# A change to a kernel

A Trainium2 kernel in raw Bass. Each change is traced through the code before it is run; then its result is given, and at the end why.

## The inputs

The reference program's inputs, by name, type and shape:

~~~text
x: float32 [6250, 256]
src: int32 [106250]
dst: int32 [106250]
edge_attr_16: float32 [106250, 16]
edge_attr_4: float32 [106250, 4]
edge_attr_64: float32 [106250, 64]
L0_gnn_W_up0: float32 [64, 64]
L0_gnn_W_up1: float32 [64, 64]
L0_gnn_M1: float32 [16, 64]
L0_gnn_M2: float32 [64, 64]
L0_gnn_M3: float32 [64, 64]
L0_gnn_M4: float32 [64, 256]
L0_gnn_W_lin0: float32 [64, 64]
L0_gnn_W_lin1: float32 [64, 64]
L0_gnn_Wsc0: float32 [64, 64]
L0_gnn_Wsc1: float32 [64, 64]
L0_gnn_Wc0: float32 [64, 5]
L0_gnn_Wc1: float32 [64, 4]
L0_gnn_WB0: float32 [64, 64]
L0_gnn_WB1: float32 [64, 64]
L0_gnn_gamma0: float32 [64]
L0_gnn_beta0: float32 [64]
L0_gnn_gamma1: float32 [64]
L1_gnn_W_src: float32 [256, 256]
L1_gnn_gamma: float32 [256]
L1_gnn_beta: float32 [256]
L2_gnn_W: float32 [256, 256]
L2_gnn_W_e: float32 [64, 256]
L2_gnn_att_src: float32 [8, 32]
L2_gnn_att_dst: float32 [8, 32]
L2_gnn_att_edge: float32 [8, 32]
L2_gnn_bias: float32 [256]
L2_gnn_gamma: float32 [256]
L2_gnn_beta: float32 [256]
L3_gnn_W: float32 [256, 256]
L3_gnn_att_src: float32 [8, 32]
L3_gnn_att_dst: float32 [8, 32]
L3_gnn_bias: float32 [256]
L3_gnn_gamma: float32 [256]
L3_gnn_beta: float32 [256]
~~~

## The kernel

This version passes the check below. Parts that the changes do not touch are left out, as marked.

~~~python
from contextlib import ExitStack
import numpy as np
import concourse.bass as bass
from concourse import mybir
F32 = mybir.dt.float32
BF16 = mybir.dt.bfloat16
I32 = mybir.dt.int32
ALU = mybir.AluOpType
ACT = mybir.ActivationFunctionType
AX = mybir.AxisListType
DVE = mybir.EngineType.DVE
PE = mybir.EngineType.PE
# ... lines 13 to 34 left out
U = 16
NB = ST // U
U2 = 8
NB2 = ST // U2
# ... lines 39 to 42 left out
LW = 4 * P + 1
HD = 2 * H * (U + 1) + P + 1
# ... lines 45 to 47 left out
    def inc(self, ins, by=1):
# ... lines 49 to 55 left out
def scope(nc, sems, gathers=()):
    es = ExitStack()
    got = {s: es.enter_context(nc.semaphore(s)) for s in sems}
    def clear():
        ids = sorted(h.num for h in got.values())
        start = ids[0]
        for a, b in zip(ids, ids[1:] + [None]):
            if b != a + 1:
                nc.all_engine_barrier(sems_to_clear=range(start, a + 1))
                start = b
    es.callback(clear)
    return es, got | dict(gathers)
# ... lines 68 to 88 left out
def skewed(eng, times, ahead, behind):
    ahead(0, 0, 0)
    for t in range(1, 4):
        ahead(t, t % 2, t // 2)
        behind(t - 1, (t - 1) % 2, (t - 1) // 2)
    with eng.Fori(2, times // 2) as i:
        ahead(i * 2, 0, i)
        behind(i * 2 - 1, 1, i - 1)
        ahead(i * 2 + 1, 1, i)
        behind(i * 2, 0, i)
    behind(times - 1, 1, times // 2 - 1)
# ... lines 100 to 105 left out
def later(i):
    return not isinstance(i, int) or i > 0
def known(eng, value):
    return value if isinstance(value, int) else eng.lower_val(value)
def reach(eng, sem, value):
    if not isinstance(value, int) or value > 0:
        eng.wait_ge(sem, value)
# ... lines 113 to 118 left out
class Projection:
    names = ["w", "fold", "st", "ag", "ep", "sq", "rc", "h", "tr", "ht", "mm", "o", "st0", "st1", "kp", "sum", "sc"]
    def __init__(self, nc, k, tag, s, es, outputs, width, split=False, att=None, self_score=False):
        self.nc, self.k, self.outputs, self.split, self.att, self.self_score = nc, k, outputs, split, att, self_score
        self.S = {n: s[tag + n] for n in self.names}
        def sb(name, shape):
            return es.enter_context(nc.sbuf_tensor(tag + name, shape, F32))
# ... lines 126 to 140 left out
        self.psT = es.enter_context(nc.psum_tensor(tag + "psT", [P, 2, 512], F32))
        self.psO = es.enter_context(nc.psum_tensor(tag + "psO", [P, 2, 512], F32))
# ... lines 143 to 150 left out
        nc, S, b = self.nc, self.S, t % 2
# ... lines 152 to 164 left out
        nc, S, k, at = self.nc, self.S, self.k, slice(t * G, (t + 1) * G)
# ... lines 166 to 171 left out
        nc, S, k = self.nc, self.S, self.k
# ... lines 173 to 193 left out
        to, of = self.hT[:, n % 2, :, :].rearrange("p q c -> p (q c)"), self.psT[:, n % 2, 0:2 * P]
# ... lines 195 to 211 left out
        nc, S, t = self.nc, self.S, n // G
# ... lines 213 to 234 left out
        nc, S, w = self.nc, self.S, self.w
# ... lines 236 to 268 left out
def prepare(nc, k, load_weights):
    names = ["ld", "pd", "fill", "pool", "lf", "cnt", "c", "tile", "step", "gx", "gs", "f", "tr", "ev", "mt", "me", "ms",
             "ml", "nx", "pn", "sc", "sl", "st", "hd", "v", "ct", "cv", "pa", "xl", "xt", "tl", "fx"]
    soft = ["gd", "gr"] + [n + str(b) for n in "ge" for b in range(3)]
    es, s = scope(nc, ["prep_" + n for n in names] + ["p0" + n for n in Projection.names],
                  [("prep_" + n, k.gathered.pop()) for n in soft])
    with es:
        S = {n: s["prep_" + n] for n in names + soft}
        def sb(name, shape, dt=F32):
            return es.enter_context(nc.sbuf_tensor("prep_" + name, shape, dt))
# ... lines 279 to 318 left out
        by = sb("by", [NB, 5, U])
# ... lines 320 to 329 left out
        ps = [es.enter_context(nc.psum_tensor(f"prep_ps{i}", [P, 512], F32)) for i in range(4)]
        pj = Projection(nc, k, "p0", s, es, [(k.table, 0, D), (k.skip, D, D)], 2 * D, split=True)
        block = es.enter_context(nc.Block())
        @block.sync
        def _(sp):
# ... lines 335 to 365 left out
            for a in range(3):
                sp.dma_start(by[:, a, :], k.meta[1 + a, 0:ST].rearrange("(b u) -> b u", u=U)).then_inc(S["hd"], 16)
            sp.dma_start(lastp[1:NB, :], k.meta[2, 0:ST].rearrange("(b u) -> b u", u=U)[0:NB - 1, U - 1:U],
                         allow_slow_non_contiguous=True).then_inc(S["hd"], 16)
# ... lines 370 to 374 left out
            for a in (3, 4):
                sp.dma_start(by[:, a, :], k.meta[1 + a, 0:ST].rearrange("(b u) -> b u", u=U)).then_inc(S["hd"], 16)
# ... lines 377 to 483 left out
        def _(v):
# ... lines 485 to 555 left out
            v.sem_inc(S["mt"], 1)
# ... lines 557 to 587 left out
            v.sem_inc(S["mt"], 1)
# ... lines 589 to 591 left out
            K = U + 1
            nc.vector.memset(heads[:, 0:2 * H * K], LOW).then_inc(S["ct"], 1)
            v.wait_ge(S["hd"], 16 * 6)
# ... lines 595 to 606 left out
            v.sem_inc(S["ct"], 1)
# ... lines 608 to 614 left out
def project(nc, k, tag, load_weights, weight_loads, outputs, width, att=None, self_score=False):
    es, s = scope(nc, [tag + n for n in Projection.names])
    with es:
        pj = Projection(nc, k, tag, s, es, outputs, width, att=att, self_score=self_score)
        S = pj.S
        block = es.enter_context(nc.Block())
# ... lines 621 to 665 left out
def aggregate(nc, k, tag, w_e, att_edge):
    names = ["idx0", "idx1", "idx2", "idx3", "sel", "off", "ha", "hb", "acc", "cl", "go", "deg", "w", "wz", "v",
             "lf0", "lf1", "lf2", "lf3", "fe", "ev", "es0", "es1", "es2", "es3"]
    es, s = scope(nc, [tag + n for n in names], [(tag + n, k.gathered.pop()) for n in ("gat0", "gat1", "gat2", "gat3")])
    with es:
        S = {n: s[tag + n] for n in names + ["gat0", "gat1", "gat2", "gat3"]}
        def sb(name, shape, dt=F32):
            return es.enter_context(nc.sbuf_tensor(tag + name, shape, dt))
        def pt(name, shape):
            return es.enter_context(nc.psum_tensor(tag + name, shape, F32))
        W = D + 2
        Q = U2 // 2
        HALF = W // 2
        NF = (ET + EU - 1) // EU
        idx = [sb(f"idx{b}", [P, U2], I32) for b in range(4)]
        rows = [sb(f"rows{b}", [P, U2, W]) for b in range(4)]
        sel = [sb(f"sel{b}", [P, U2, P]) for b in range(4)]
        f = [sb(f"f{b}", [P, EU, C]) for b in range(4)]
        fT = sb("fT", [P, 4, EU // 2 * P])
        res = sb("res", [2 * H, 4, EU // 2, P])
        we = sb("we", [P, D])
        av = sb("av", [P, D])
        fold = sb("fold", [P, H])
        V = sb("V", [P, 2 * H])
        psA = pt("psA", [P, 2, 3, 512])
        psF = pt("psF", [P, 512])
        psS = pt("psS", [2 * H, 512])
        block = es.enter_context(nc.Block())
        f_sem, e_sem = [S[f"lf{b}"] for b in range(4)], [S[f"es{b}"] for b in range(4)]
        i_sem, r_sem = [S[f"idx{b}"] for b in range(4)], [S[f"gat{b}"] for b in range(4)]
        per = 16 * U2
        AGE = 4
        def eras(eng, body):
            for t in range(AGE):
                body(t, t, 0, True)
            with eng.Fori(1, (NF - 1) // AGE) as i:
                for c in range(AGE):
                    body(i * AGE + c, c, i, True)
            for t in range((NF - 1) // AGE * AGE, NB2):
                body(t, t % AGE, t // AGE, t < NF)
        def turns(c, i):
            return i * (AGE // 4) + c // 4
        @block.sync
        def _(sp):
            for o in (0, 1):
                sp.dma_start(we[o * C:(o + 1) * C, :], w_e).then_inc(S["w"], 16)
            sp.dma_start(av[:, :], att_edge.rearrange("h c -> (h c)").partition_broadcast(P)).then_inc(S["w"], 16)
            def load(t, c, i, left):
                b, n = c % 4, turns(c, i)
                if later(n):
                    sp.wait_ge(r_sem[b], n * per)
                sp.dma_start(idx[b][:, :], k.src_of[:, ds(t * U2, U2)]).then_inc(i_sem[b], 16)
                if left and later(n):
                    sp.wait_ge(S["ha"], t - 3)
                if left and not (isinstance(t, int) and t == NF - 1):
                    sp.dma_start(f[b][:, :, :], tiles(k.attr[ds(t * (EU * P), EU * P), :])).then_inc(f_sem[b], 16)
                elif left:
                    whole = FT - t * EU
                    sp.dma_start(f[b][:, 0:whole, :], tiles(k.attr[t * EU * P:FT * P, :])).then_inc(f_sem[b], 16)
                    sp.dma_start(f[b][0:LE, whole, :], k.attr[FT * P:E, :]).then_inc(f_sem[b], 16)
# ... lines 726 to 731 stand in the diff
                for u in range(U2):
                    if u % Q == 0:
# ... lines 734 to 739 stand in the diff
            eras(g, gather)
        @block.tensor
        def _(pe):
            def turn(t, b, n):
                pe.wait_ge(f_sem[b], n * 16 + (32 if isinstance(t, int) and t == NF - 1 else 16))
                reach(pe, S["fe"], t)
                for j in range(EU // 2):
                    nc.tensor.transpose(psF[:, j * P:(j + 1) * P],
                                        f[b][:, 2 * j:2 * j + 2, :].rearrange("p u f -> p (u f)"), k.ident[:, :])
            def attribute(t, b):
                pe.wait_ge(S["fe"], t + 1)
                reach(pe, S["ev"], t)
                return nc.tensor.matmul(psS[:, :], V[:, :], fT[:, b, :], start=True, stop=True)
            def sums(t, b, half):
                reach(pe, S["acc"], t * U2 + Q * (half - 1))
                to = psA[:, half]
                for n in range(Q):
                    u = half * Q + n
                    if n == 3:
                        ins = nc.tensor.matmul(to[:, 2, 0:W], sel[b][:, u, :], rows[b][:, u, :], start=True, stop=True)
                        continue
                    for o in range(2):
                        ins = nc.tensor.matmul(to[:, o, n * HALF:(n + 1) * HALF], sel[b][:, u, :],
                                               rows[b][:, u, o * HALF:(o + 1) * HALF], start=True, stop=True)
                return ins
            def multiply(t, c, i, left):
                b, n = c % 4, turns(c, i)
                if left:
                    turn(t, b, n)
                pe.wait_ge(S["sel"], t + 1)
                pe.wait_ge(r_sem[b], n * per + per)
                sums(t, b, 0).then_inc(S["ha"], 1)
                ins = sums(t, b, 1)
                if not isinstance(t, int) or 1 <= t <= NF:
                    ins = attribute(t - 1, (b - 1) % 4)
                ins.then_inc(S["hb"], 1)
            pe.wait_ge(S["cl"], 4)
            pe.wait_ge(S["v"], 3)
            eras(pe, multiply)
        @block.scalar
        def _(a):
            def leave(t, b, n):
                a.wait_ge(S["ha"], t + 1)
                reach(a, S["hb"], t - 2)
                nc.scalar.activation(fT[:, b, :], psF[:, :], ACT.Copy).then_inc(S["fe"], 1)
            def result(t, b, n):
                a.wait_ge(S["hb"], t + 2)
                if later(n):
                    a.wait_ge(e_sem[b], n * 16)
                nc.scalar.activation(res[:, b, :, :].rearrange("p n e -> p (n e)"), psS[:, :], ACT.Copy
                                     ).then_inc(S["ev"], 1)
                a.wait_ge(S["ev"], t + 1)
                a.dma_start(k.edge_tab[ds(t * EU, EU), :].rearrange("(n r) (h e) -> (r h) n e", r=2, h=H),
                            res[:, b, :, :]).then_inc(e_sem[b], 16)
            def one_hot(t, b):
                reach(a, S["hb"], t - 3)
                for u in range(U2):
                    ins = nc.scalar.activation(sel[b][:, u, :], k.iota[:, :], ACT.Abs, bias=k.dst_in[:, ds(t * U2 + u, 1)],
# ... lines 798 to 802 left out
            def body(t, c, i, left):
                if left:
                    leave(t, c % 4, turns(c, i))
                if not (isinstance(t, int) and t >= NB2 - 2):
                    one_hot(t + 2, (c + 2) % 4)
                if not isinstance(t, int) or 1 <= t <= NF:
# ... lines 809 to 815 left out
        def _(v):
# ... lines 817 to 829 left out
            def add(t, c, i, left):
                _, at = nc.values_load_multi_w_load_instructions(
                    k.node_tile[0:1, ds(t * U2, U2)], engines=[DVE], min_val=0, max_val=NT - 1,
                    skip_runtime_bounds_check_because="made in prepare() from counts of at most NT - 1")
                for half in range(2):
                    v.wait_ge(S["hb" if half else "ha"], t + 1)
                    of = psA[:, half]
                    for n in range(Q):
                        u = half * Q + n
                        ready = known(v, t * U2 + u)
# ... lines 840 to 845 left out
                        if u == 0 and isinstance(t, int) and t == 0:
# ... lines 847 to 854 left out
def convolve(nc, k, tag):
    names = ["idx0", "idx1", "lr0", "lr1", "ls0", "ls1", "w", "wf", "sel", "z", "sk", "y", "x", "msg", "mm", "acc",
             "rt", "rx", "m1", "a1", "m2", "a2", "m3", "a3", "tp", "cl", "go"]
    gats = ["gat00", "gat01", "gat10", "gat11"]
    es, s = scope(nc, [tag + n for n in names], [(tag + n, k.gathered.pop()) for n in gats])
    QB = UC // 2
    EC = QB * P
    with es:
        S = {n: s[tag + n] for n in names + gats}
        def sb(name, shape, dt=F32):
            return es.enter_context(nc.sbuf_tensor(tag + name, shape, dt))
        def pt(name, shape):
            return es.enter_context(nc.psum_tensor(tag + name, shape, F32))
# ... lines 868 to 886 left out
        block = es.enter_context(nc.Block())
# ... lines 888 to 898 left out
        def is_one(t):
            return not isinstance(t, int) or t < NBC
# ... lines 901 to 924 left out
        def _(g):
            for w in (m1, m2, m3):
                g.memset(w[:], 0.0).then_inc(S["wf"], 1)
            def gather(t, b, i):
                g.wait_ge(i_sem[b], i * 16 + 16)
                for m in range(2):
# ... lines 931 to 933 left out
                    g.sem_inc(S["go"], 1)
# ... lines 935 to 1077 left out
        def _(v):
# ... lines 1079 to 1111 left out
            def add(t, m, at):
                for q in range(2):
                    v.wait_ge(S["mm"], t * 4 + (2 * m + q + 1))
                    for u in range(2):
# ... lines 1116 to 1118 left out
                        if isinstance(t, int) and t + m + q + u == 0:
# ... lines 1120 to 1124 left out
            def body(t, b, i):
                first = isinstance(t, int) and t == 0
# ... lines 1127 to 1137 left out
def contract(nc, k, tag):
    names = ["w", "skip0", "skip1", "tr", "at", "lin", "a", "sq", "c", "b", "out", "o"]
    es, s = scope(nc, [tag + n for n in names])
    with es:
        S = {n: s[tag + n] for n in names}
        def sb(name, shape):
            return es.enter_context(nc.sbuf_tensor(tag + name, shape, F32))
        def pt(name, shape):
            return es.enter_context(nc.psum_tensor(tag + name, shape, F32))
# ... lines 1147 to 1162 left out
        block = es.enter_context(nc.Block())
# ... lines 1164 to 1302 left out
def batch_norm(nc, k, tag, gammas, betas, vectors, ptag, load_weights, outputs, att=None):
# ... lines 1304 to 1306 left out
    es, s = scope(nc, [tag + n for n in names] + [ptag + n for n in Projection.names], [] if vectors else [(f"{tag}g{b}", k.gathered.pop()) for b in range(2)])
    with es:
        S = {n: s[tag + n] for n in names}
        if not vectors:
            S |= {f"g{b}": s[f"{tag}g{b}"] for b in range(2)}
        def sb(name, shape):
            return es.enter_context(nc.sbuf_tensor(tag + name, shape, F32))
# ... lines 1314 to 1323 left out
        ps = es.enter_context(nc.psum_tensor(tag + "ps", [P, 2, 512], F32))
        pj = Projection(nc, k, ptag, s, es, outputs, D, att=att)
        block = es.enter_context(nc.Block())
# ... lines 1327 to 1445 left out
                nc.vector.tensor_tensor(out, out, each(mean[:, 0:wd]), ALU.subtract).then_inc(S["d"], 1)
            for t in range(NG):
                center(t, t % 2, t // 2)
            if att:
                pj.fold(v)
            v.wait_ge(S["sum2"], NG)
            if vectors:
                three = ps[:, 1, C:D].rearrange("p (x c) -> p c x", x=3)
                nc.vector.tensor_reduce(std[:, 0:C], three, AX.X, ALU.add).then_inc(S["r"], 1)
                nc.vector.tensor_scalar(scale[:, 0:C], ps[:, 1, 0:C], 1.0 / N, EPS, ALU.mult, ALU.add).then_inc(S["r"], 1)
                v.wait_ge(S["r"], 2)
                nc.vector.tensor_scalar(scale[:, C:D].rearrange("p (x c) -> p x c", x=3),
                                        std[:, 0:C].unsqueeze(1).broadcast_to([P, 3, C]),
                                        1.0 / (3.0 * N), EPS, ALU.mult, ALU.add).then_inc(S["r"], 2)
            else:
                nc.vector.tensor_scalar(scale[:, :], ps[:, 1, 0:D], 1.0 / N, EPS, ALU.mult, ALU.add).then_inc(S["r"], 4)
            v.wait_ge(S["sd"], 1)
            v.wait_ge(S["row"], 16 * (len(gammas) + len(betas)))
            nc.vector.reciprocal(scale[:, :], std[:, :]).then_inc(S["r"], 1)
            v.wait_ge(S["r"], 5)
            nc.vector.tensor_tensor(scale[:, :], scale[:, :], gamma[:, :], ALU.mult).then_inc(S["r"], 1)
            v.wait_ge(S["r"], 6)
            v.wait_ge(S["d"], NG)
            def apply(t, b, i):
                reach(v, S["x"], t - 1)
                nc.vector.tensor_tensor(tt[:, b], group(t), each(scale[:, :]), ALU.mult).then_inc(S["t"], 1)
            def residual(t, b, i):
                v.wait_ge(S["t"], t + 1)
                nc.vector.tensor_tensor(tt[:, b, :, 0:wd], tt[:, b, :, 0:wd], each(beta[:, 0:wd]), ALU.add).then_inc(S["u"], 1)
                v.wait_ge(S["u"], t + 1)
                x = k.x[:, t * G:(t + 1) * G, :]
                if vectors:
                    nc.vector.tensor_tensor(x[:, :, 0:C], x[:, :, 0:C], tt[:, b, :, 0:C], ALU.add)
                    xv = x[:, :, C:D].rearrange("p g (c x) -> p g x c", x=3)
                    nc.vector.tensor_tensor(xv, xv, tt[:, b, :, C:D].rearrange("p g (x c) -> p g x c", x=3),
                                            ALU.add).then_inc(S["x"], 1)
                else:
                    nc.vector.scalar_tensor_tensor(out=x, in0=tt[:, b], scalar=0.0, in1=x, op0=ALU.max,
                                                   op1=ALU.add).then_inc(S["x"], 1)
            apply(0, 0, 0)
            for t in range(NG + 3):
                if t + 1 < NG:
                    apply(t + 1, (t + 1) % 2, (t + 1) // 2)
                if t < NG:
                    residual(t, t % 2, t // 2)
                    v.wait_ge(S["x"], t + 1)
                    pj.moments(v, t)
                if 1 <= t <= NG:
                    pj.norm(v, t - 1)
                if att and t >= 3:
                    pj.keep(v, t - 3)
            if att:
                pj.scores(v)
def gat(nc, k, tag, edge, own):
    names = ["ix0", "ix1", "ix2", "ln0", "ln1", "ln2", "hd0", "hd1", "hd2", "ae0", "ae1", "ae2", "bc",
             "init", "oh", "z", "zt", "loc", "tb", "tr", "lev", "arg", "cc", "cp", "cs", "al", "rs", "d", "dt", "w",
             "msg", "sel", "acc", "c", "v", "mx", "go", "sp"]
    es, s = scope(nc, [tag + n for n in names], [(tag + f"ga{b}", k.gathered.pop()) for b in range(3)])
    with es:
        S = {n: s[tag + n] for n in names + ["ga0", "ga1", "ga2"]}
        RW = TW + (H if own else 0)
        K = U + 1
        HU = H * U
        Q = U // 4
        HALF = RW // 2
        def sb(name, shape, dt=F32):
            return es.enter_context(nc.sbuf_tensor(tag + name, shape, dt))
        def pt(name, shape):
            return es.enter_context(nc.psum_tensor(tag + name, shape, F32))
        idx = [sb(f"idx{b}", [P, U], I32) for b in range(3)]
        rows = [sb(f"rows{b}", [P, U, RW]) for b in range(3)]
        bc = sb("bc", [P, U * P], BF16)
        ln = [sb(f"ln{b}", [HU, LW], BF16) for b in range(3)]
        LU = LW if own else LW - P
        hd = [sb(f"hd{b}", [1, HD]) for b in range(3)]
        ae = [sb(f"ae{b}", [HU, P]) for b in range(3)] if edge else None
        oneT = sb("oneT", [P, U * P], BF16)
        sel = sb("sel", [P, U, P])
        z = sb("z", [P, H, U])
        zz = sb("zz", [HU, P])
        sc = sb("sc", [HU, P])
        fwd = sb("fwd", [HU, P])
        loc = sb("loc", [HU, P])
        m1 = sb("m1", [HU, P])
        mx = sb("mx", [HU, P])
        df = sb("df", [HU, P])
        tf = sb("tf", [1, H, K])
        tb = sb("tb", [1, H, K])
        of = sb("of", [1, H, K])
        ob = sb("ob", [1, H, K])
        inc = sb("inc", [1, 2, HU])
        cin = sb("cin", [HU, 2])
        arg = sb("arg", [1, H])
        al = sb("al", [1, H])
        minus = sb("minus", [1, H])
        if own:
            me = sb("me", [HU, P])
        psE = pt("psE", [P, 512])
        psT = pt("psT", [HU, 512])
        psA = pt("psA", [P, 2, 3, 512])
        block = es.enter_context(nc.Block())
        ix, lns, hds, aes, gas = ([S[n + str(b)] for b in range(3)] for n in ("ix", "ln", "hd", "ae", "ga"))
        quarter = [S["zt"], S["tb"], S["cc"], S["dt"]]
        turned, others, ends_, starts = slice(0, P), slice(P, 2 * P), slice(2 * P, 3 * P), slice(0, P)
        factor, brought = slice(3 * P, 3 * P + H), slice(3 * P + H, 3 * P + H + 2)
        full = 16 * U
        pen, pref, suf = slice(0, P), slice(P + 1, 2 * P + 1), slice(2 * P + 1, 3 * P + 1)
        nextp, last = slice(1, P + 1), slice(3 * P + 1, LW)
        def summed(eng, t, q):
            reach(eng, quarter[q], t + 2)
        @block.sync
        def _(sp):
            def load(t, b, i):
                if later(i):
                    sp.wait_ge(gas[b], i * full)
                sp.dma_start(idx[b][:, :], k.src_of[:, ds(t * U, U)]).then_inc(ix[b], 16)
                reach(sp, S["oh"], t)
                sp.dma_start(bc[:, :], k.dst_rows[ds(t * U, U)].rearrange("t e -> (t e)").partition_broadcast(P)
                             ).then_inc(S["bc"], 16)
                if later(i):
                    sp.wait_ge(S["d"], t - 2)
                sp.dma_start(ln[b][:, 0:LU], k.lines[ds(t * U, U), 0:LU].unsqueeze(0).broadcast_to([H, U, LU])
                             ).then_inc(lns[b], 16)
                if edge:
                    sp.dma_start(ae[b][:, :], k.edge_steps[ds(t * U, U), :].rearrange("u (h e) -> h u e", h=H)
                                 ).then_inc(aes[b], 16)
                if later(i):
                    sp.wait_ge(S["dt"], t - 2)
                sp.dma_start(hd[b][:, :], k.heads[ds(t, 1), :]).then_inc(hds[b], 16)
# ... lines 1575 to 1587 stand in the diff
            triples(g, NB, gather)
        @block.tensor
        def _(pe):
            def tiles_of(t):
                return nc.values_load_multi_w_load_instructions(
                    k.node_of[0:1, ds(t * K, U)], engines=[PE], min_val=0, max_val=NT - 1,
                    skip_runtime_bounds_check_because="made in prepare() from counts of at most NT - 1")[1]
            def spread(t, at):
                pe.wait_ge(S["oh"], t + 1)
                reach(pe, S["z"], t)
                for u in range(U):
                    ins = nc.tensor.matmul(psE[:, u * 3 * H:(u + 1) * 3 * H], oneT[:, u * P:(u + 1) * P],
                                           wide(k.recv[:, ds(at[u], 1), :]), start=True, stop=True)
                ins.then_inc(S["sp"], 1)
            def sums(t, b, q):
                half = q // 2
                if q % 2 == 0:
                    pe.wait_ge(S["msg"], t * 2 + (half + 1))
                    pe.wait_ge(S["sel"], t * 2 + (half + 1))
                reach(pe, S["acc"], t * U + Q * (q - 1))
                to = psA[:, q % 2]
                for n in range(Q):
                    u = q * Q + n
                    if n == 3:
                        ins = nc.tensor.matmul(to[:, 2, 0:RW], sel[:, u, :], rows[b][:, u, :], start=True, stop=True)
                        continue
                    for o in range(2):
                        ins = nc.tensor.matmul(to[:, o, n * HALF:(n + 1) * HALF], sel[:, u, :],
                                               rows[b][:, u, o * HALF:(o + 1) * HALF], start=True, stop=True)
                return ins
            def turn(t):
                pe.wait_ge(S["z"], t + 1)
                reach(pe, S["msg"], t * 2)
                reach(pe, S["rs"], t)
                nc.tensor.transpose(psT[:, turned], z[:, :, :].rearrange("p h u -> p (h u)"), k.ident[:, :]
                                    ).then_inc(S["zt"], 1)
            def edges_of(t):
                pe.wait_ge(S["loc"], t + 1)
                nc.tensor.transpose(psT[0:1, ends_], loc[:, P - 1:P], k.ident[:, :])
                nc.tensor.transpose(psT[0:1, starts], loc[:, 0:1], k.ident[:, :]).then_inc(S["tb"], 1)
            def columns(t, b, i):
                pe.wait_ge(S["cp"], t + 1)
                for a in range(2):
                    ins = nc.tensor.matmul(psT[0:HU, brought][:, a:a + 1], inc[0:1, a, :], k.ones[0:1, 0:1],
                                           start=True, stop=True)
                ins.then_inc(S["cc"], 1)
            def factors(t, b, i):
                pe.wait_ge(S["al"], t + 1)
                pe.wait_ge(S["cs"], t + 1)
                pe.wait_ge(hds[b], i * 16 + 16)
                at = hd[b][0:1, 2 * H * K:2 * H * K + P]
                nc.tensor.matmul(psT[:, factor], at, al[0:1, :], start=True, stop=False)
                nc.tensor.matmul(psT[:, factor], at, minus[0:1, :], start=False, stop=True)
            def back(t):
                pe.wait_ge(S["d"], t + 1)
                if own:
                    nc.tensor.transpose(psT[:, others], me[:, :], k.ident[:, :])
                nc.tensor.transpose(psT[:, turned], df[:, :], k.ident[:, :]).then_inc(S["dt"], 1)
            def body(t, b, i):
                before = (b - 1) % 3
                first = isinstance(t, int) and t == 0
                last_one = isinstance(t, int) and t == NB - 1
# ... lines 1650 to 1668 left out
            triples(pe, NB, body)
            for q in range(4):
                sums(NB - 1, (NB - 1) % 3, q).then_inc(quarter[q], 1)
        @block.scalar
        def _(a):
            def one_hot(t, half):
                u0 = half * (U // 2)
                if not (isinstance(t, int) and t == 0):
                    summed(a, t - 1, half * 2 + 1)
                for u in range(u0, u0 + U // 2):
                    ins = nc.scalar.activation(sel[:, u, :], k.iota[:, :], ACT.Abs, bias=k.dst_in[:, ds(t * U + u, 1)],
                                               scale=-1.0)
                ins.then_inc(S["c"], 1)
                a.wait_ge(S["c"], t * 2 + (half + 1))
                part = sel[:, u0:u0 + U // 2, :]
                nc.scalar.activation(part, part, ACT.Relu, bias=k.ones[:, 0:1], scale=-1.0).then_inc(S["sel"], 1)
            def body(t, b, i):
                if not (isinstance(t, int) and t == 0):
                    one_hot(t - 1, 1)
                a.wait_ge(S["tb"], t + 1)
                reach(a, S["lev"], t)
                nc.scalar.activation(tf[0:1, :, 1:K], psT[0:1, ends_].rearrange("o (h u) -> o h u", h=H), ACT.Copy)
                nc.scalar.activation(tb[0:1, :, 0:U], psT[0:1, starts].rearrange("o (h u) -> o h u", h=H), ACT.Copy
                                     ).then_inc(S["tr"], 1)
                a.wait_ge(S["lev"], t + 1)
                reach(a, S["cc"], t)
                nc.scalar.activation(inc[0:1, 0, :].rearrange("o (h u) -> o h u", h=H), of[0:1, :, 0:U], ACT.Copy)
                nc.scalar.activation(inc[0:1, 1, :].rearrange("o (h u) -> o h u", h=H), ob[0:1, :, 1:K], ACT.Copy
                                     ).then_inc(S["cp"], 1)
                a.wait_ge(S["arg"], t + 1)
                reach(a, S["dt"], t)
                nc.scalar.activation(al[:, :], arg[:, :], ACT.Exp).then_inc(S["al"], 1)
                a.wait_ge(S["cc"], t + 1)
                reach(a, S["d"], t)
                nc.scalar.activation(cin[:, :], psT[0:HU, brought], ACT.Copy).then_inc(S["cs"], 1)
                a.wait_ge(S["dt"], t + 1)
                by = rows[b][:, :, 0:TW].rearrange("p u (h c) -> p h u c", c=HW)[:, :, :, CH]
                if own:
                    nc.scalar.activation(rows[b][:, :, TW:RW].rearrange("p u h -> p h u"),
                                         psT[:, others].rearrange("p (h u) -> p h u", h=H), ACT.Copy)
                nc.scalar.activation(by, psT[:, turned].rearrange("p (h u) -> p h u", h=H), ACT.Exp)
                nc.scalar.activation(psT[:, turned], psT[:, turned], ACT.Exp).then_inc(S["w"], 1)
                one_hot(t, 0)
            triples(a, NB, body)
            one_hot(NB - 1, 1)
        @block.vector
        def _(v):
            for t_, c_ in ((tb, LOW), (of, LOW), (minus, -1.0), (tf, LOW), (ob, LOW)):
                nc.vector.memset(t_[:, :] if t_ is minus else t_[:, :, :], c_).then_inc(S["init"], 1)
            nc.vector.memset(k.acc[:, :, :], 0.0).then_inc(S["init"], 1)
            v.wait_ge(S["init"], 6)
            def transpose_hot(t, b, i):
                v.wait_ge(S["bc"], t * 16 + 16)
                reach(v, S["sp"], t)
                nc.vector.tensor_scalar(oneT[:, :], bc[:, :], k.lane[:, 0:1], None, ALU.is_equal
                                        ).then_inc(S["oh"], 1)
            def score(t, b, i):
                v.wait_ge(gas[b], i * full + full)
                v.wait_ge(S["sp"], t + 1)
                reach(v, S["zt"], t)
                a_src = rows[b][:, :, 0:TW].rearrange("p u (h c) -> p h u c", c=HW)[:, :, :, CH]
                part = psE[:, 0:U * 3 * H].rearrange("p (u q h) -> p q h u", q=3, h=H)
                nc.vector.tensor_tensor(z[:, :, :], a_src, part[:, 0], ALU.add).then_inc(S["v"], 1)
                v.wait_ge(S["v"], t * 9 + 1)
                nc.vector.tensor_tensor(z[:, :, :], z[:, :, :], part[:, 1], ALU.add).then_inc(S["v"], 1)
                v.wait_ge(S["v"], t * 9 + 2)
                nc.vector.tensor_tensor(z[:, :, :], z[:, :, :], part[:, 2], ALU.add).then_inc(S["z"], 1)
            def within(t, b, i):
                v.wait_ge(S["zt"], t + 1)
                v.wait_ge(lns[b], i * 16 + 16)
                reach(v, S["tb"], t)
                useless = k.mask[:, ds(t, 1)]
                if edge:
                    v.wait_ge(aes[b], i * 16 + 16)
                    nc.vector.scalar_tensor_tensor(out=zz[:, :], in0=psT[:, turned], scalar=useless, in1=ae[b][:, :],
                                                   op0=ALU.add, op1=ALU.add).then_inc(S["v"], 1)
                else:
                    nc.vector.tensor_scalar(zz[:, :], psT[:, turned], useless, None, ALU.add).then_inc(S["v"], 1)
                v.wait_ge(S["v"], t * 9 + 3)
                nc.vector.scalar_tensor_tensor(out=sc[:, :], in0=zz[:, :], scalar=0.2, in1=zz[:, :], op0=ALU.mult,
                                               op1=ALU.max).then_inc(S["v"], 1)
                v.wait_ge(S["v"], t * 9 + 4)
                nc.vector.tensor_tensor_scan(fwd[:, :], ln[b][:, pen], sc[:, :], LOW, ALU.add, ALU.max
                                             ).then_inc(S["v"], 1)
                v.wait_ge(S["v"], t * 9 + 5)
                nc.vector.tensor_tensor_scan(loc[:, ::-1], ln[b][:, nextp][:, ::-1], fwd[:, ::-1], LOW, ALU.add, ALU.max
                                             ).then_inc(S["loc"], 1)
            def between(t, b, i):
                nc.vector.tensor_copy(tf[0:1, :, 0], of[0:1, :, U]).then_inc(S["v"], 1)
                v.wait_ge(hds[b], i * 16 + 16)
                v.wait_ge(S["tr"], t + 1)
                v.wait_ge(S["v"], t * 9 + 6)
                reach(v, S["cp"], t)
                def line(t_):
                    return t_[0:1, :, :].rearrange("o h u -> o (h u)")
                nc.vector.tensor_tensor_scan(line(ob)[:, ::-1], hd[b][0:1, H * K:2 * H * K][:, ::-1], line(tb)[:, ::-1],
                                             LOW, ALU.add, ALU.max).then_inc(S["v"], 1)
                nc.vector.tensor_tensor_scan(line(of), hd[b][0:1, 0:H * K], line(tf), LOW, ALU.add, ALU.max
                                             ).then_inc(S["lev"], 1)
                v.wait_ge(S["v"], t * 9 + 7)
                reach(v, S["al"], t)
                nc.vector.tensor_tensor(arg[0:1, :], tf[0:1, :, 0], ob[0:1, :, 0], ALU.subtract).then_inc(S["v"], 1)
                v.wait_ge(S["v"], t * 9 + 8)
                nc.vector.tensor_scalar(arg[0:1, :], arg[0:1, :], 0.0, hd[b][0:1, HD - 1:HD], ALU.min, ALU.mult
                                        ).then_inc(S["arg"], 1)
                v.wait_ge(S["lev"], t + 1)
            def differ(t, b, i):
                v.wait_ge(S["cs"], t + 1)
                reach(v, S["dt"], t)
                nc.vector.scalar_tensor_tensor(out=m1[:, :], in0=ln[b][:, pref], scalar=cin[:, 0:1], in1=loc[:, :],
                                               op0=ALU.add, op1=ALU.max).then_inc(S["v"], 1)
                v.wait_ge(S["v"], t * 9 + 9)
                nc.vector.scalar_tensor_tensor(out=mx[:, :], in0=ln[b][:, suf], scalar=cin[:, 1:2], in1=m1[:, :],
                                               op0=ALU.add, op1=ALU.max).then_inc(S["mx"], 1)
                v.wait_ge(S["mx"], t + 1)
                if own:
                    nc.vector.tensor_tensor(me[:, :], ln[b][:, last], mx[:, :], ALU.mult)
# ... lines 1786 to 1795 left out
            def add(t, at, q):
                summed(v, t, q)
                of = psA[:, q % 2]
                for n in range(Q):
                    u = q * Q + n
# ... lines 1801 to 1822 left out
            def body(t, b, i):
                first = isinstance(t, int) and t == 0
# ... lines 1825 to 1829 left out
                if not (isinstance(t, int) and t == NB - 1):
# ... lines 1831 to 1838 left out
                if first:
                    v.sem_inc(S["rs"], 1)
# ... lines 1841 to 1850 left out
def attend(nc, k, tag, bias, gamma, beta, own, out=None):
    names = ["row", "ld0", "ld1", "h", "d", "ex", "t", "y", "sa", "ag", "ep", "sq", "sh", "n", "u", "x", "s0", "s1", "ag2", "gm"]
    es, s = scope(nc, [tag + n for n in names])
    with es:
        S = {n: s[tag + n] for n in names}
        def sb(name, shape):
            return es.enter_context(nc.sbuf_tensor(tag + name, shape, F32))
# ... lines 1858 to 1878 left out
        psY = es.enter_context(nc.psum_tensor(tag + "psY", [P, 2, NK, 2, D], F32))
        block = es.enter_context(nc.Block())
# ... lines 1881 to 1990 left out
                v.wait_ge(S["sa"], t + 1)
                for g in range(G):
                    ins = nc.vector.bn_aggr(mv[:, t % 2, g, :], raw[:, g, :])
                ins.then_inc(S["ag"], 1)
                v.wait_ge(S["ag"], t + 1)
                nc.vector.tensor_scalar(var[:, t % 2, :], mv[:, t % 2, :, 1], EPS, None, ALU.add).then_inc(S["ep"], 1)
            def scale(t):
                v.wait_ge(S["sq"], t + 1)
                nc.vector.reciprocal(rst[:, t % 2, :], std[:, t % 2, :]).then_inc(S["ag2"], 1)
                v.wait_ge(S["ag2"], t + 1)
                nc.vector.scalar_tensor_tensor(out=shf[:, t % 2, :], in0=mv[:, t % 2, :, 0], scalar=-1.0,
                                               in1=rst[:, t % 2, :], op0=ALU.mult, op1=ALU.mult).then_inc(S["sh"], 1)
            def finish(t):
                v.wait_ge(S["n"], t + 1)
                yt, xt = y[:, t % 2], k.x[:, group(t), :]
                nc.vector.tensor_tensor(yt, yt, each(gamma_row), ALU.mult).then_inc(S["gm"], 1)
                if not own:
                    v.wait_ge(S["h"], t + 1)
                nc.vector.tensor_tensor(xt, xt, each(beta_row), ALU.add).then_inc(S["u"], 1)
                v.wait_ge(S["u"], t + 1)
                v.wait_ge(S["gm"], t + 1)
                nc.vector.tensor_tensor(xt, xt, yt, ALU.add).then_inc(S["x"], 1)
            mean(0)
            for t in range(NG + 1):
                if t + 1 < NG:
                    mean(t + 1)
                if t < NG:
                    moments(t)
                if t >= 1:
                    finish(t - 1)
                if t < NG:
                    scale(t)
            v.wait_ge(S["x"], NG)
def build(nc, ins, out):
    k = Net()
    k.x_in, k.src, k.dst = ins["x"], ins["src"], ins["dst"]
    k.rbf, k.sh, k.attr = ins["edge_attr_16"], ins["edge_attr_4"], ins["edge_attr_64"]
    w0 = {n[7:]: a for n, a in ins.items() if n.startswith("L0_")}
    k.w = w0
    def dram(name, shape, dt=F32):
        return nc.dram_tensor(name, shape, dt).ap()
    k.src_tab = dram("src_tab", [ET, P], I32)
    k.dst_tab = dram("dst_tab", [ET, P + 2], I32)
    k.rbf_steps = dram("rbf_steps", [SP_, P * 16])
    k.sh_steps = dram("sh_steps", [SP_, P * 4])
    k.edge_tab = dram("edge_tab", [ET + 1, H * P])
    k.edge_steps = dram("edge_steps", [SP_, H * P])
    k.dst_rows = dram("dst_rows", [SP_, P], BF16)
    k.lines = dram("lines", [SP_, LW], BF16)
    k.heads = dram("heads", [NB, HD])
    k.meta = dram("meta", [6, SP_])
    k.table = dram("rows", [NP, D])
    k.skip = dram("skip", [NP, D])
    k.sender_rows = dram("sender_rows", [NP, TW])
    with ExitStack() as es:
        def sb(name, shape, dt=F32):
            return es.enter_context(nc.sbuf_tensor(name, shape, dt))
        k.gathered = [es.enter_context(nc.semaphore(f"gathered{b}")) for b in range(24)]
        k.x = sb("x_nodes", [P, NT, D])
        k.src_of = sb("src_of", [P, SP_], I32)
        k.dst_in = sb("dst_in", [P, SP_])
        k.node_tile = sb("node_tile", [1, SP_], I32)
        k.node_of = sb("node_of", [1, NB * (U + 1)], I32)
        k.tile_of = sb("tile_of", [P, Z], I32)
        k.mask = sb("mask", [P, NB])
        k.ident = sb("ident", [P, P])
        k.ones = sb("ones", [P, P])
        k.iota = sb("iota", [P, P])
        k.lane = sb("lane", [P, 1])
        k.rstd = sb("rstd", [P, NT])
        k.shift = sb("shift", [P, NT])
        k.deg = sb("deg", [P, NT])
        k.recv = sb("recv", [P, NT, 3 * H], BF16)
        k.own = sb("own", [P, NT, H])
        def weights0(sp, w, sem):
            for q in range(2):
                for o, n in ((0, 0 if q == 0 else 1), (1, 1)):
                    for m, name in enumerate(("W_up", "Wsc")):
                        sp.dma_start(w[o * C:(o + 1) * C, q, m * 128 + o * C:m * 128 + (o + 1) * C],
                                     w0[f"{name}{n}"]).then_inc(sem, 16)
        prepare(nc, k, weights0)
        def plain(sp, w, sem):
            for q in range(2):
                sp.dma_start(w[:, q, 0:D], ins["L1_gnn_W_src"][q * P:(q + 1) * P, :]).then_inc(sem, 16)
        def by_heads(name):
            def load(sp, w, sem):
                for q in range(2):
                    sp.dma_start(w[:, q, 0:TW].rearrange("p (h c) -> p h c", c=HW)[:, :, 0:CH],
                                 ins[name][q * P:(q + 1) * P, :].rearrange("p (h c) -> p h c", c=CH)).then_inc(sem, 16)
            return load
        with nc.sbuf_tensor("acc0", [P, NT, D], F32) as k.acc:
            convolve(nc, k, "c0")
            contract(nc, k, "t0")
            batch_norm(nc, k, "b0", [(0, w0["gamma0"])] + [(C * n, w0["gamma1"]) for n in (1, 2, 3)],
                       [(0, w0["beta0"])], True, "p1", plain, [(k.table, 0, D)])
        with nc.sbuf_tensor("acc1", [P, NT, D + 2], F32) as k.acc:
            aggregate(nc, k, "g1", ins["L2_gnn_W_e"], ins["L2_gnn_att_edge"])
            batch_norm(nc, k, "b1", [(0, ins["L1_gnn_gamma"])], [(0, ins["L1_gnn_beta"])], False, "p2",
                       by_heads("L2_gnn_W"), [(k.sender_rows, 0, TW)],
                       att=(ins["L2_gnn_att_src"], ins["L2_gnn_att_dst"]))
        for layer in (2, 3):
            g = {n[7:]: a for n, a in ins.items() if n.startswith(f"L{layer}_")}
            last = layer == 3
            if last:
                project(nc, k, "p3", by_heads("L3_gnn_W"), 2, [(k.sender_rows, 0, TW)], None,
                        att=(g["att_src"], g["att_dst"]), self_score=True)
            with nc.sbuf_tensor(f"acc{layer}", [P, NT, TW + (H if last else 0)], F32) as k.acc:
                gat(nc, k, f"g{layer}", edge=not last, own=last)
                attend(nc, k, f"a{layer}", g["bias"], g["gamma"], g["beta"], own=last, out=out if last else None)
def kernel(**inputs):
    import concourse.bacc as bacc
    from concourse.bass_utils import run_bass_kernel_spmd
    nc = bacc.Bacc("TRN2", target_bir_lowering=False, num_devices=1)
    arrays, aps = {}, {}
    for name, a in inputs.items():
# ... lines 2106 to 2111 left out
~~~

## The check

Each version is built for the chip and then run in the instruction-level simulator with its race detector on. The run must end, and the outputs must be finite and agree with the reference within bounds. A version can fail by a data race, a semaphore race, a deadlock, NaN or inf, wrong values, a read of memory that it has not written, or a refusal by the build. The simulator fills memory that was never written with NaN and refuses most reads of bytes that still belong to an earlier tile. The race detector takes semaphore waits and drains, with what follows from them, as order. Queue order serves between TensorE's matmuls and transposes, except in the row-tile case below; on another engine it does not order a compute instruction's write after an earlier compute instruction's read, whatever the distance. It also counts as data races, when nothing orders them, two engines on one PSUM bank and 32-partition quadrant, reads included; two matmuls from different row tiles of one tiling mode into one bank and quadrant; and two Pool instructions in which different Q7 cores both read or both write the same 16 partitions, the cores being counted from each operand's start partition. A wait on an engine's compute instruction covers its earlier compute instructions. Most reads of SBUF or PSUM bytes last written under another tensor's name are refused, padding included.

## Change 1, to the kernel above

~~~diff
--- before.py
+++ after.py
@@ -726,6 +726,14 @@
             eras(sp, load)
         @block.gpsimd
         def _(g):
+            def landed(t, b, n, u):
+                if u >= 0:
+                    g.wait_ge(r_sem[b], n * (16 * U2) + 16 * (u + 1))
+                elif isinstance(t, int) and t == 0:
+                    return
+                else:
+                    g.wait_ge(r_sem[(b - 1) % 4], (n if b else n - 1) * (16 * U2) + 16 * (U2 + u + 1))
+                g.sem_inc(S["go"], 1)
             def gather(t, c, i, left):
                 b, n = c % 4, turns(c, i)
                 g.wait_ge(i_sem[b], n * 16 + 16)
@@ -734,6 +742,8 @@
                         if later(n):
                             g.wait_ge(S["hb" if u else "ha"], t - 1)
                         g.sem_inc(S["go"], 1)
+                    if u % 2 == 0:
+                        landed(t, b, n, u - 4)
                     g.indirect_dma_start(rows[b][:, u, 0:D], None, k.table,
                                          bass.IndirectOffsetOnAxis(ap=idx[b][:, u:u + 1], axis=0)
                                          ).then_inc(r_sem[b], 16)
@@ -1575,13 +1585,21 @@
             triples(sp, NB, load)
         @block.gpsimd
         def _(g):
+            def landed(t, b, i, u):
+                if u >= 0:
+                    g.wait_ge(gas[b], i * full + 16 * (u + 1))
+                elif isinstance(t, int) and t == 0:
+                    return
+                else:
+                    g.wait_ge(gas[(b - 1) % 3], (i if b else i - 1) * full + 16 * (U + u + 1))
+                g.sem_inc(S["go"], 1)
             def gather(t, b, i):
                 g.wait_ge(ix[b], i * 16 + 16)
-                behind = {0: S["dt"], 5: S["zt"], 7: S["tb"], 9: S["cc"]}
+                reach(g, S["dt"], t - 1)
+                g.sem_inc(S["go"], 1)
                 for u in range(U):
-                    if u in behind:
-                        reach(g, behind[u], t if u else t - 1)
-                        g.sem_inc(S["go"], 1)
+                    if u % 2 == 0:
+                        landed(t, b, i, u - 4)
                     g.indirect_dma_start(rows[b][:, u, 0:TW], None, k.sender_rows,
                                          bass.IndirectOffsetOnAxis(ap=idx[b][:, u:u + 1], axis=0)
                                          ).then_inc(gas[b], 16)
~~~

### Trace

1. The hunks, in order.
- Hunk 1 (`aggregate`, Pool block): adds `landed(t, b, n, u)`, which waits on `r_sem[b]` or on `r_sem[(b - 1) % 4]` and then increments `S["go"]`.
- Hunk 2 (`aggregate`, `gather`): at each even `u`, calls `landed(t, b, n, u - 4)` before the indirect DMA into `rows[b][:, u, 0:D]`.
- Hunk 3 (`gat`, Pool block): adds a like `landed` over `gas[b]`, with three slots and `full = 16 * U = 256`. It removes `behind`, with the waits on `dt` at u=0, `zt` at u=5, `tb` at u=7 and `cc` at u=9. It puts `reach(g, S["dt"], t - 1)` and one `sem_inc` ahead of the loop, and calls `landed` at each even `u`.
No buffer, shape or PSUM bank is changed.

2. Names and operands. In `aggregate`, `r_sem` is defined before the blocks and U2 = 8. In `gat`, `gas`, `full` and `U` = 16 exist before the Pool block. The waits take integers or loop expressions, as `g.wait_ge(i_sem[b], n * 16 + 16)` does. `S["go"]` is in both name lists, and the printed lines show no wait on it, so a larger count misleads no printed reader. This closes.

3. Index arithmetic in `aggregate`.
- For t=0, b=0, n=0, the calls are `landed(-4)`, `landed(-2)`, `landed(0)` and `landed(2)`. The first two return. The third, before DMA 4, waits `r_sem[0] >= 16`. The fourth, before DMA 6, waits 48.
- For t=1, b=1, n=0, `landed(-4)` waits `r_sem[0] >= 0 + 16 * (8 - 4 + 1) = 80`. `landed(-2)` waits 112.
- For t=4, b=0, n=1, the previous slot is 3 and `(n if b else n - 1)` is 0, so the wait is `r_sem[3] >= 80`. That is tile 3, which is right.
- In a middle trip of the loop, t = 4i + c and n = i. For c=0 the base is (i-1)*128 on slot 3, and for the others i*128 on slot c-1.
- In the tail, t % 4 and t // 4 follow the same rule.
The values name the intended DMAs.

4. Index arithmetic in `gat`. For t=0, u=4 waits `gas[0] >= 16`, u=6 waits 48, and u=14 waits 16*11 = 176. For t=1, u=0 waits `gas[0] >= 16 * (16 - 4 + 1) = 208`, and u=2 waits 240. For t=3, b=0, i=1, the wait is `gas[2] >= 0 + 208`. The slots are right here too.

5. Can a new wait block for ever? The target of each is at most the total of DMAs already issued by the same Pool queue: before DMA 4 of a tile, four DMAs have been issued, giving 64 possible increments against a target of 16. At u=0 of the next tile, all eight (or sixteen) DMAs of the previous one have been issued. These completions need no later Pool instruction. No deadlock arises.

6. Do the removed waits in `gat` expose `rows[b]`? Gather t overwrites the slot used by tile t-3. Its last readers are `sums(t - 3, b, q)` on TensorE. By `summed`, quarter 3 of t-3 is done when `S["dt"] >= t - 1`, and the three earlier quarters were issued before it on TensorE, where a wait covers an engine's earlier instructions. `reach(g, S["dt"], t - 1)` stands before u=0 in the new code as well. For t=3 it demands dt >= 2, which `back(1)` gives. ScalarE's and VectorE's use of tile t-3's rows precedes the `sums`, through `S["w"]` and `S["msg"]`. The lines placing `sums` within `body` are left out, so this rests on the printed definition of `summed`. The removed `zt`, `tb` and `cc` waits at value t concern tile t-1 and are later than what the slot needs. They paced the issue and guarded no printed access.

7. `idx[b]` is reloaded only after `sp.wait_ge(gas[b], i * full)` or `sp.wait_ge(r_sem[b], n * per)`, each a full count of that slot, so no read of an index is overtaken. `rows[b]` in `aggregate` keeps its `ha` and `hb` waits at `t - 1`. The data side closes.

8. The next question is which increments can satisfy an intermediate wait. At t=0 in `aggregate`, the Pool queue issues four DMAs, u=0 to 3, each `.then_inc(r_sem[b], 16)` on `r_sem[0]`, with no completion wait among them. Then `g.wait_ge(r_sem[0], 16)` runs. The Trainium skill, in the DMA page, says a DMA's 16 comes from engines that finish independently, +1 each, and that with two DMAs in flight on one semaphore an early increment of the later DMA can fill the count of the earlier. So the value 16 may be reached by any mix of the increments of DMAs 0, 1, 2 and 3. The base is n*128 and does not separate them.

9. Does sharing a queue bring order? The same page says two DMAs through the same engine are not ordered in their writes, and nothing orders DMAs across the 16 engines. The four gathers are all issued from GpSimd, but no wait stands between them. At t=0, u=6 the wait for 48 stands with six DMAs issued and no completion among them pinned, since the wait for 16 itself named none. Nothing closes the question: different increments can meet these waits.

10. Its printed waits on gather semaphores, `n * per + per` on TensorE, `n * per` and `i * full` on SP and `i * full + full` on VectorE, ask for all DMAs issued on that slot. The printed waits on gather semaphores, `n * per + per` on TensorE, `n * per` and `i * full` on SP and `i * full + full` on VectorE, ask for all DMAs issued on that slot. With every increment issued so far required, only one set of increments meets them. The slot's next gathers follow SP's full-count wait and the index load. The new waits at 16, 48, 80 and 112 ask for a proper part of a set in flight, so they are of a new kind.

11. Does data depend on them? Nothing reads `rows` on the strength of a partial wait; consumers still use full counts. The values computed should therefore be right, and no data race follows. The fault is confined to the semaphore discipline, but the check counts a wait that different increments can meet as a failure in its own right.

12. `gat` carries the same fault: at t=0, u=4 its wait for 16 on `gas[0]` has four DMAs outstanding. `aggregate` runs before `gat`, so its first tile meets the fault first, at u=4.

13. Weighing: the arithmetic, slot reuse, indices and liveness all hold, and `reach(g, S["dt"], t - 1)` still covers `rows`. What stays open is the wait on a partial count of several DMAs in flight on one semaphore, present on every schedule at `landed(0, 0, 0, 0)`. It would be harmless only if the check took the gathers of one queue as completing in order, which the skill denies. The forecast is a semaphore race in `aggregate`.

Verdict before the run: it fails with a semaphore race (chance of passing: 27 in 100).

### Result

The version failed with a semaphore race.

~~~text
SemaphoreRace: Pool (I-6151) waits for semaphore $111 gathered11 >= 16, which can be met by Pool (I-6139) (incremented it to 16) and also by Pool (I-6148) (incremented it to 64): on hardware the wait may pass after either.
~~~

## Trying a fix

Step 8 found it: the wait `gathered11 >= 16` at u=4 of tile 0 has four gathers in flight, I-6139 taking the count to 16 and I-6148 to 64. A repair must ask for every increment issued; step 12's twin in `gat` is mended too.

~~~diff
--- before.py
+++ after.py
@@ -743,6 +743,6 @@
                             g.wait_ge(S["hb" if u else "ha"], t - 1)
                         g.sem_inc(S["go"], 1)
-                    if u % 2 == 0:
-                        landed(t, b, n, u - 4)
+                    if u % 4 == 0:
+                        landed(t, b, n, u - 1)
                     g.indirect_dma_start(rows[b][:, u, 0:D], None, k.table,
                                          bass.IndirectOffsetOnAxis(ap=idx[b][:, u:u + 1], axis=0)
@@ -1599,6 +1599,6 @@
                 g.sem_inc(S["go"], 1)
                 for u in range(U):
-                    if u % 2 == 0:
-                        landed(t, b, i, u - 4)
+                    if u % 4 == 0:
+                        landed(t, b, i, u - 1)
                     g.indirect_dma_start(rows[b][:, u, 0:TW], None, k.sender_rows,
                                          bass.IndirectOffsetOnAxis(ap=idx[b][:, u:u + 1], axis=0)
~~~

Before u=4 of tile 0 the wait becomes 64, the total of the four gathers issued. At u=0 it asks for the previous slot's full 128, or 256 in `gat`. Later increments follow the wait in Pool's program, so no partial count remains. At most four gathers stay in flight, keeping the change's bound. No completion needs a later Pool instruction. A hidden fault from the removed `zt`, `tb` and `cc` waits is possible, but `dt` covers the slot. Chance of passing: 88 in 100.

The patched version passed the check.

The run confirms that full-count waits close the race; the `gat` hunk was not tested alone, and the patched version was not run on a chip. The patch cures the fault but adds more order than needed: before each fourth gather all earlier ones must land, so the rolling overlap is given up. "keeping the change's bound" is inexact: the change allowed five in flight (u-3 to u+1), the patch four. "A repair must ask for every increment issued" is too strict: separate semaphores for the gathers in flight, each waited on at its full count, would also name the DMA waited for and could keep the rolling overlap.

## Why change 1 failed

The rule that decides the case is the message's: a wait that different increments can meet is a semaphore race. The DMA page of the Trainium skill agrees, since a later DMA's early completions can fill a shared semaphore's count. Before the change, the printed waits on these semaphores asked for a slot's full count, and the slot's next gathers came only after SP's full-count wait and the index load.

On a chip the ambiguity is real, but no printed consumer relies on the partial count: TensorE waits `n * per + per`. Only the pacing would loosen, so results should stay right (not run).

The trace in hindsight. Step 8 decided it, and it holds: the wait it singled out is the one the message reports. Recounted: 80 and 112 in `aggregate`, and 176, 208 and 240 in `gat`, all match the formulas. Step 6 rested on the printed definition of `summed`, the lines of TensorE's `body` being left out, as it said. The patched version keeps `reach(g, S["dt"], t - 1)` without the `zt`, `tb` and `cc` waits and passes, which supports step 6. Step 12's second fault, the wait for 16 on `gas[0]`, was not reported by the failing run; in the patched version the waits there ask for every increment issued on the semaphore.

To carry over. When a change paces DMAs by a count on their shared semaphore, compare the count with everything already issued on it: a wait for less than that total can be met by different DMAs, even when all come from one queue, unless each increment left uncounted is ordered after the counted ones. A wait for the whole total issued so far is safe when each later increment is ordered after the wait or after the counted increments. The same holds for a semaphore per group, waited on at its full count.
